# A change to a kernel

A Trainium2 kernel in raw Bass for eight cores. Each change is traced through the code before it is run; then its result is given, and at the end why.

## The reference

~~~python
import numpy as np
import jax
import jax.numpy as jnp
def _softmax(x, axis=-1):
    return jax.nn.softmax(x, axis=axis)
def _gelu(x):
    return jax.nn.gelu(x, approximate=True)
def _silu(x):
    return jax.nn.silu(x)
def _sigmoid(x):
    return jax.nn.sigmoid(x)
def _layernorm(x, axis=-1, eps=1e-05):
    m = jnp.mean(x, axis=axis, keepdims=True)
    v = jnp.var(x, axis=axis, keepdims=True)
    return (x - m) / jnp.sqrt(v + eps)
def _scatter_add(tgt, idx, src, axis=0):
    return tgt.at[idx].add(src)
def _segment_sum(src, seg, n):
    return jax.ops.segment_sum(src, seg, n)
kernel_name = 'mk_adj_resnorm_d1_adj_r2_dd10dc'
def setup_inputs(seed: int=0):
    np.random.seed(seed)
    _w = jnp.asarray
    def _rec_inputs():
        import jax
        import jax.numpy as jnp
        _gk = jax.random.key(seed)
        x = -0.0005207 + 1.001 * jax.random.normal(jax.random.fold_in(_gk, 1), (8192, 128), jnp.float32)
        _w = (1.0 + jnp.arange(8192, dtype=jnp.float32)) ** (-0.5)
        _w = _w / _w.mean()
        _pij = jnp.clip(0.00195312 * _w[:, None] * _w[None, :], 0.0, 1.0)
        _a = jax.random.uniform(jax.random.fold_in(_gk, 2), (8192, 8192)) < _pij
        _a = jnp.logical_or(_a, jnp.eye(8192, dtype=bool))
        _af = _a.astype(jnp.float32)
        _af = _af * jax.random.uniform(jax.random.fold_in(_gk, 3), (8192, 8192), jnp.float32, 0.05, 1)
        adj = _af
        return (x, adj)
    x, adj = _rec_inputs()
    def _L0_gnn_setup():
        import jax, jax.numpy as jnp
        import numpy as np
        ALPHA = 0.1
        N, F = (8192, 128)
        key = jax.random.key(seed)
        k1, k2, k3 = jax.random.split(key, 3)
        x = jax.random.normal(k1, (N, F), dtype=jnp.float32)
        adj = jax.random.uniform(k2, (N, N), dtype=jnp.float32)
        h = jax.random.normal(k3, (N, F), dtype=jnp.float32)
        return {'x': x, 'adj': adj, 'h': h}
    _L0_gnn_all = _L0_gnn_setup()
    _L0_gnn_in = {k: v for k, v in _L0_gnn_all.items() if k in ('h',)}
    del _L0_gnn_all
    return {'x': x, 'adj': adj, 'L0_gnn_h': _L0_gnn_in['h']}
def reference(x, adj, L0_gnn_h):
    import jax
    import jax.numpy as jnp
    def _L0_gnn_ref(x, adj, h):
        import jax, jax.numpy as jnp
        import numpy as np
        ALPHA = 0.1
        N, F = (8192, 128)
        return (1.0 - ALPHA) * (adj @ x) + ALPHA * h
    x = _layernorm(x + _L0_gnn_ref(x, adj, L0_gnn_h), axis=-1)
    return x
_drawn_inputs = setup_inputs
def setup_inputs(seed=0):
    import zlib
    import numpy as np
    out = dict(_drawn_inputs(seed))
    spreads = {}
    factors = {}
    for name, (base, spread) in spreads.items():
        noise = np.random.default_rng([zlib.crc32(name.encode()), seed]).standard_normal(out[name].shape)
        drawn = base * np.exp(spread * noise) if base else spread * noise
        out[name] = jnp.asarray(drawn.astype(out[name].dtype))
    for name, factor in factors.items():
        out[name] = (out[name] * factor).astype(out[name].dtype)
    return out
~~~

## The kernel

This version passes the check below.

~~~python
from contextlib import ExitStack
import numpy as np
import concourse.bass as bass
from concourse import mybir
from concourse.alu_op_type import AluOpType as ALU
CORES = 8
P = 128
N = 8192
F = 128
C = 4
W = C * P
G = N // W // CORES
T = N // W
KS = N // P
HALVES = 2
PART = C // HALVES
HALF = PART * P
ALPHA = 0.1
KEEP = 1.0 - ALPHA
EPS = 1e-5
RAW_COLUMNS, HEAD_COLUMNS, REST_COLUMNS = 16384, 6144, 6144
PAIRED = [1] * 3 + [2] * 14 + [1] * 14
FIRST = [2] * 5 + [1] * 8
SECOND = [1] * 12
TAIL = [1] * 4
LAST_BLOCKS = 2
ALL_ROWS = (0, C)
def pieces_of(groups):
    pieces, next_k = [], [0] * G
    for gs, sizes, rows in groups:
        for size in sizes:
            pieces.append((gs, next_k[gs[0]], size, rows))
            for g in gs:
                next_k[g] += size
    return pieces, next_k
PIECES, REACHED = pieces_of([((0,), [1], ALL_ROWS), ((1,), [1], ALL_ROWS), ((0, 1), PAIRED, ALL_ROWS), ((0,), FIRST, ALL_ROWS),
                             ((1,), SECOND + TAIL, ALL_ROWS)])
assert REACHED == [KS, KS - LAST_BLOCKS]
BULK = len(PIECES) - len(TAIL)
PIECES += [((1,), KS - LAST_BLOCKS, LAST_BLOCKS, (0, PART))]
PIECES += [((1,), k, 1, (PART, C)) for k in range(KS - LAST_BLOCKS, KS)]
END_OF_HALF = [len(PIECES) - LAST_BLOCKS - 1, len(PIECES) - 1]
LAST_OF = [max(n for n in range(BULK) if g in PIECES[n][0]) for g in range(G)]
def columns(piece):
    gs, _, blocks, (row, row_end) = piece
    return blocks * len(gs) * (row_end - row) * P
ENDS = np.cumsum([columns(piece) for piece in PIECES]).tolist()
LOADS = []
for n, (gs, k, _, _) in enumerate(PIECES):
    if 0 in gs and k % C == 0:
        LOADS.append(("x", k // C))
    LOADS.append(("adj", n))
AT = {load: i for i, load in enumerate(LOADS)}
def around(sizes, ring_columns):
    places, over, at = [], [], 0
    for size in sizes:
        if at + size > ring_columns:
            at = 0
        meets = [n for n, place in enumerate(places) if place.start < at + size and at < place.stop]
        over.append(max(meets, default=-1) + 1)
        places.append(slice(at, at + size))
        at += size
    return places, over
LOAD_SIZES = [C * F if what == "x" else columns(PIECES[i]) for what, i in LOADS]
PIECE_SIZES = [columns(piece) for piece in PIECES]
RAW_PLACE, RAW_NEEDS = around(LOAD_SIZES, RAW_COLUMNS)
HEAD_PLACE, HEAD_NEEDS = around(PIECE_SIZES, HEAD_COLUMNS)
REST_PLACE, REST_NEEDS = around(PIECE_SIZES, REST_COLUMNS)
assert max(HEAD_NEEDS + REST_NEEDS) <= END_OF_HALF[0]
COPY_AFTER, TURN_AFTER, VAR_AFTER, HALF_STD_AFTER, NEWTON_AFTER, NEWTON_STEPS = 4, 5, 7, 10, 10, 4
LOW_PARTS = [0, PART]
RESIDUAL_AT = [5 + 3 * g for g in range(G)]
SPLIT_AT = [at + 2 for at in RESIDUAL_AT]
LAY_AT = [at + 3 for at in SPLIT_AT]
def build(nc, x, adj, h, out):
    fp32, fp32r = mybir.dt.float32, mybir.dt.float32r
    ACT = mybir.ActivationFunctionType
    with ExitStack() as ctx:
        def sbuf(name, shape, dtype=fp32):
            return ctx.enter_context(nc.sbuf_tensor(name, shape, dtype))
        def psum(name):
            return ctx.enter_context(nc.psum_tensor(name, [P, W], fp32))
        def sem(name):
            return ctx.enter_context(nc.semaphore(name))
        raw = sbuf("raw", [P, RAW_COLUMNS])
        head = sbuf("head", [P, HEAD_COLUMNS], fp32r)
        rest = sbuf("rest", [P, REST_COLUMNS], fp32r)
        x_head = sbuf("x_head", [P, KS * F], fp32r)
        x_rest = sbuf("x_rest", [P, KS * F], fp32r)
        identity = sbuf("identity", [P, P])
        identity_r = sbuf("identity_r", [P, P], fp32r)
        residual = sbuf("residual", [P, G, C * F])
        residual_head = sbuf("residual_head", [P, G, C * F], fp32r)
        residual_rest = sbuf("residual_rest", [P, G, C * F], fp32r)
        y_t = sbuf("y_t", [P, W])
        last_t = sbuf("last_t", [P, W])
        centered = sbuf("centered", [P, C * F])
        normed = sbuf("normed", [P, G, C * F])
        stats = sbuf("stats", [P, G, C, 6])
        mean_var = sbuf("mean_var", [P, G, C, 2])
        minus_mean = sbuf("minus_mean", [P, G, C])
        eps_quarter = sbuf("eps_quarter", [P, 1])
        unused_root = sbuf("unused_root", [P, 1])
        half_std = sbuf("half_std", [P, G, C])
        inverse = sbuf("inverse", [P, G, C])
        ratio = sbuf("ratio", [P, G, C])
        std = sbuf("std", [P, G, C])
        rstd = sbuf("rstd", [P, G, C])
        acc = [psum(f"acc_{g}") for g in range(G)]
        tail = [psum(f"tail_{part}") for part in range(HALVES)]
        rows = [[psum(f"rows_{g}_{part}") for part in range(HALVES)] for g in range(G)]
        landed = {load: sem(f"{load[0]}_landed_{load[1]}") for load in LOADS}
        h_landed = sem("h_landed")
        head_ready = sem("head_ready")
        rest_ready = sem("rest_ready")
        piece_used = sem("piece_used")
        residual_steps = sem("residual_steps")
        residual_head_ready = sem("residual_head_ready")
        residual_rest_ready = sem("residual_rest_ready")
        y_t_ready = sem("y_t_ready")
        tail_ready = sem("tail_ready")
        last_t_ready = sem("last_t_ready")
        rows_ready = sem("rows_ready")
        stats_ready = sem("stats_ready")
        var_ready = sem("var_ready")
        minus_mean_ready = sem("minus_mean_ready")
        half_std_ready = sem("half_std_ready")
        centered_ready = sem("centered_ready")
        std_steps = sem("std_steps")
        rstd_ready = sem("rstd_ready")
        low_normed = [sem(f"low_normed_{g}") for g in range(G)]
        high_normed = [sem(f"high_normed_{g}") for g in range(G)]
        stored = sem("stored")
        zeroed = sem("zeroed")
        identity_ready = sem("identity_ready")
        identity_r_ready = sem("identity_r_ready")
        eps_ready = sem("eps_ready")
        block = ctx.enter_context(nc.Block())
        def raw_of(load):
            return raw[:, RAW_PLACE[AT[load]]]
        def head_of(load):
            what, i = load
            return x_head[:, i * C * F:(i + 1) * C * F] if what == "x" else head[:, HEAD_PLACE[i]]
        def rest_of(load):
            what, i = load
            return x_rest[:, i * C * F:(i + 1) * C * F] if what == "x" else rest[:, REST_PLACE[i]]
        def rows_of(g, c):
            return rows[g][c // PART][:, c % PART * F:(c % PART + 1) * F]
        @block.sync
        def _(sp):
            for load in LOADS:
                what, i = load
                if RAW_NEEDS[AT[load]]:
                    sp.wait_ge(rest_ready, RAW_NEEDS[AT[load]])
                if what == "x":
                    source = x[i]
                else:
                    source = adj[P * (ENDS[i] - columns(PIECES[i])):P * ENDS[i]].rearrange("(p w) -> p w", p=P)
                sp.dma_start(raw_of(load), source).then_inc(landed[load], 16)
                if load == ("adj", 3):
                    sp.dma_start(residual[:, :, :], h).then_inc(h_landed, 16)
            for g in range(G):
                if LOW_PARTS[g]:
                    sp.wait_ge(low_normed[g], 1)
                sp.wait_ge(high_normed[g], 1)
                sp.dma_start(out[:, g, :], normed[:, g, :]).then_inc(stored, 16)
            sp.wait_ge(stored, 16 * G)
        @block.gpsimd
        def _(pool):
            nc.gpsimd.memset(eps_quarter[:, :], EPS / 4).then_inc(eps_ready, 1)
            nc.gpsimd.memset(identity[:, :], 0.0).then_inc(zeroed, 1)
            pool.wait_ge(zeroed, 1)
            nc.gpsimd.affine_select(out=identity[:, :], in_=identity[:, :], compare_op=ALU.not_equal,
                                    fill=1.0, base=0, pattern=[[-1, P]],
                                    channel_multiplier=1).then_inc(identity_ready, 1)
        @block.scalar
        def _(act):
            def copy_acc(g):
                act.wait_ge(piece_used, LAST_OF[g] + 1)
                if g > 0:
                    act.wait_ge(rows_ready, HALVES * g)
                nc.scalar.activation(y_t[:, :], acc[g][:, :], ACT.Copy, scale=KEEP).then_inc(y_t_ready, 1)
            def make_half_std(g):
                act.wait_ge(var_ready, g + 1)
                nc.scalar.activation(half_std[:, g, :], mean_var[:, g, :, 1], ACT.Sqrt, scale=0.25,
                                     bias=eps_quarter[:, :]).then_inc(half_std_ready, 1)
            def center(g):
                act.wait_ge(minus_mean_ready, g + 1)
                if g > 0:
                    act.wait_ge(high_normed[g - 1], 1)
                for c in range(LOW_PARTS[g], C):
                    last = nc.scalar.activation(centered[:, c * F:(c + 1) * F], rows_of(g, c),
                                                ACT.Identity, bias=minus_mean[:, g, c:c + 1])
                last.then_inc(centered_ready, 1)
            def scale(g):
                act.wait_ge(centered_ready, g + 1)
                act.wait_ge(rstd_ready, g + 1)
                for c in range(LOW_PARTS[g], C):
                    last = nc.scalar.activation(normed[:, g, c * F:(c + 1) * F], centered[:, c * F:(c + 1) * F],
                                                ACT.Copy, scale=rstd[:, g, c:c + 1])
                last.then_inc(high_normed[g], 1)
            def split_residual(g):
                act.wait_ge(residual_steps, 2 * (g + 1))
                nc.scalar.copy(residual_head[:, g, :], residual[:, g, :]).then_inc(residual_head_ready, 1)
            act.wait_ge(eps_ready, 1)
            nc.scalar.activation(unused_root[:, :], eps_quarter[:, :], ACT.Sqrt)
            act.wait_ge(identity_ready, 1)
            nc.scalar.copy(identity_r[:, :], identity[:, :]).then_inc(identity_r_ready, 1)
            for load in LOADS:
                what, i = load
                if what == "adj":
                    for g in range(G):
                        if i == SPLIT_AT[g]:
                            split_residual(g)
                        if g < G - 1 and i == LAST_OF[g] + COPY_AFTER:
                            copy_acc(g)
                        if g < G - 1 and i == LAST_OF[g] + HALF_STD_AFTER:
                            make_half_std(g)
                act.wait_ge(landed[load], 16)
                if what == "adj" and HEAD_NEEDS[i]:
                    act.wait_ge(piece_used, HEAD_NEEDS[i])
                nc.scalar.copy(head_of(load), raw_of(load)).then_inc(head_ready, 1)
            copy_acc(G - 1)
            for g in range(G - 1):
                center(g)
            for g in range(G - 1):
                scale(g)
            make_half_std(G - 1)
            center(G - 1)
            scale(G - 1)
        @block.vector
        def _(dve):
            def make_residual(g):
                own = slice(g * C * F, (g + 1) * C * F)
                dve.wait_ge(h_landed, 16)
                dve.wait_ge(rest_ready, AT["x", g] + 1)
                nc.vector.scalar_tensor_tensor(out=residual[:, g, :], in0=residual[:, g, :], scalar=ALPHA,
                                               in1=x_rest[:, own].bitcast(fp32), op0=ALU.mult,
                                               op1=ALU.add).then_inc(residual_steps, 1)
                dve.wait_ge(residual_steps, 2 * g + 1)
                nc.vector.tensor_tensor(residual[:, g, :], residual[:, g, :], x_head[:, own].bitcast(fp32),
                                        ALU.add).then_inc(residual_steps, 1)
            def split_residual(g):
                dve.wait_ge(residual_head_ready, g + 1)
                nc.vector.tensor_tensor(residual_rest[:, g, :], residual[:, g, :],
                                        residual_head[:, g, :].bitcast(fp32),
                                        ALU.subtract).then_inc(residual_rest_ready, 1)
            def make_var(g):
                for c in range(C):
                    if c % PART == 0:
                        dve.wait_ge(rows_ready, HALVES * g + c // PART + 1)
                    nc.vector.bn_stats(stats[:, g, c, :], rows_of(g, c)).then_inc(stats_ready, 1)
                for c in range(C):
                    dve.wait_ge(stats_ready, C * g + c + 1)
                    last = nc.vector.bn_aggr(mean_var[:, g, c, :], stats[:, g, c, :])
                last.then_inc(var_ready, 1)
                dve.wait_ge(var_ready, g + 1)
                nc.vector.tensor_scalar(minus_mean[:, g, :], mean_var[:, g, :, 0], -1.0, None,
                                        ALU.mult).then_inc(minus_mean_ready, 1)
            def newton(g, step):
                if step == 0:
                    dve.wait_ge(half_std_ready, g + 1)
                    nc.vector.reciprocal(inverse[:, g, :], half_std[:, g, :]).then_inc(std_steps, 1)
                if step == 1:
                    dve.wait_ge(std_steps, 3 * g + 1)
                    nc.vector.scalar_tensor_tensor(out=ratio[:, g, :], in0=mean_var[:, g, :, 1], scalar=EPS,
                                                   in1=inverse[:, g, :], op0=ALU.add,
                                                   op1=ALU.mult).then_inc(std_steps, 1)
                if step == 2:
                    dve.wait_ge(std_steps, 3 * g + 2)
                    nc.vector.scalar_tensor_tensor(out=std[:, g, :], in0=ratio[:, g, :], scalar=0.25,
                                                   in1=half_std[:, g, :], op0=ALU.mult,
                                                   op1=ALU.add).then_inc(std_steps, 1)
                if step == 3:
                    dve.wait_ge(std_steps, 3 * g + 3)
                    nc.vector.reciprocal(rstd[:, g, :], std[:, g, :]).then_inc(rstd_ready, 1)
            def make_normed(g):
                dve.wait_ge(rstd_ready, g + 1)
                for c in range(LOW_PARTS[g]):
                    last = nc.vector.tensor_scalar(normed[:, g, c * F:(c + 1) * F], rows_of(g, c),
                                                   mean_var[:, g, c, 0:1], rstd[:, g, c:c + 1],
                                                   ALU.subtract, ALU.mult)
                last.then_inc(low_normed[g], 1)
            for load in LOADS:
                what, i = load
                if what == "adj":
                    for g in range(G):
                        if i == RESIDUAL_AT[g]:
                            make_residual(g)
                        if i == SPLIT_AT[g] + 1:
                            split_residual(g)
                        if g < G - 1 and i == LAST_OF[g] + VAR_AFTER:
                            make_var(g)
                        if g < G - 1 and 0 <= i - LAST_OF[g] - NEWTON_AFTER < NEWTON_STEPS:
                            newton(g, i - LAST_OF[g] - NEWTON_AFTER)
                dve.wait_ge(landed[load], 16)
                dve.wait_ge(head_ready, AT[load] + 1)
                if what == "adj" and REST_NEEDS[i]:
                    dve.wait_ge(piece_used, REST_NEEDS[i])
                nc.vector.tensor_tensor(rest_of(load), raw_of(load), head_of(load).bitcast(fp32),
                                        ALU.subtract).then_inc(rest_ready, 1)
            dve.wait_ge(y_t_ready, G)
            for part in range(HALVES):
                half = slice(part * HALF, (part + 1) * HALF)
                dve.wait_ge(tail_ready, part + 1)
                nc.vector.scalar_tensor_tensor(out=last_t[:, half], in0=tail[part][:, 0:HALF], scalar=KEEP,
                                               in1=y_t[:, half], op0=ALU.mult, op1=ALU.add).then_inc(last_t_ready, 1)
            make_var(G - 1)
            for step in range(NEWTON_STEPS):
                newton(G - 1, step)
            for g in range(G):
                if LOW_PARTS[g]:
                    make_normed(g)
        @block.tensor
        def _(pe):
            def sums(i):
                gs, _, _, (row, row_end) = PIECES[i]
                if i < BULK:
                    return [(acc[g][:, :], slice(n * W, (n + 1) * W)) for n, g in enumerate(gs)]
                parts = range(row // PART, row_end // PART)
                return [(tail[part][:, 0:HALF], slice(n * HALF, (n + 1) * HALF)) for n, part in enumerate(parts)]
            def multiply(i, x_parts, moving):
                _, first, blocks, _ = PIECES[i]
                width = columns(PIECES[i]) // blocks
                opens = first == 0 or i == BULK
                closes = i in LAST_OF or i in END_OF_HALF
                for j in range(blocks):
                    for x_part in x_parts:
                        for bank, cols in sums(i):
                            last = nc.tensor.matmul(
                                bank, x_part[:, (first + j) * F:(first + j + 1) * F],
                                moving[:, j * width + cols.start:j * width + cols.stop],
                                start=(opens and j == 0 and len(x_parts) == 2 and x_part is x_head),
                                stop=(closes and j == blocks - 1 and len(x_parts) == 1))
                return last
            def multiply_heads(i):
                gs, first, _, _ = PIECES[i]
                pe.wait_ge(head_ready, AT["adj", i] + 1)
                if 0 in gs and first % C == 0:
                    pe.wait_ge(rest_ready, AT["x", first // C] + 1)
                multiply(i, (x_head, x_rest), head[:, HEAD_PLACE[i]])
            def multiply_rests(i):
                pe.wait_ge(rest_ready, AT["adj", i] + 1)
                last = multiply(i, (x_head,), rest[:, REST_PLACE[i]])
                last.then_inc(tail_ready if i in END_OF_HALF else piece_used, 1)
            def lay_residual(g):
                if g == 0:
                    pe.wait_ge(identity_r_ready, 1)
                pe.wait_ge(residual_head_ready, g + 1)
                pe.wait_ge(residual_rest_ready, g + 1)
                for part in range(HALVES):
                    half = slice(part * PART * F, (part + 1) * PART * F)
                    nc.tensor.matmul(rows[g][part][:, 0:PART * F], identity_r[:, :], residual_head[:, g, half],
                                     start=True, stop=False)
                    nc.tensor.matmul(rows[g][part][:, 0:PART * F], identity_r[:, :], residual_rest[:, g, half],
                                     start=False, stop=False)
            def turn(g, source):
                for c in range(C):
                    if g == G - 1 and c % PART == 0:
                        pe.wait_ge(last_t_ready, c // PART + 1)
                    last = nc.tensor.matmul(rows_of(g, c), source[:, c * P:(c + 1) * P], identity[:, :],
                                            start=False, stop=(c % PART == PART - 1))
                    if c % PART == PART - 1:
                        last.then_inc(rows_ready, 1)
            pe.wait_ge(identity_ready, 1)
            for i in range(len(PIECES)):
                for g in range(G - 1):
                    if i == LAST_OF[g] + TURN_AFTER:
                        pe.wait_ge(y_t_ready, g + 1)
                        turn(g, y_t)
                if i < len(PIECES) - 1:
                    multiply_heads(i)
                if i > 0:
                    multiply_rests(i - 1)
                if i in LAY_AT:
                    lay_residual(LAY_AT.index(i))
            multiply_heads(len(PIECES) - 1)
            multiply_rests(len(PIECES) - 1)
            turn(G - 1, last_t)
def kernel(x, adj, L0_gnn_h):
    import concourse.bacc as bacc
    from concourse.bass_utils import run_bass_kernel_spmd
    x, adj, h = (np.asarray(a) for a in (x, adj, L0_gnn_h))
    adj_blocks = adj.reshape(CORES, G, P, C, T, P, C)
    x_tiles = x.reshape(T, P, C * F)
    h_blocks = h.reshape(CORES, G, P, C * F)
    arrays = []
    for core in range(CORES):
        order = [(core * G + t) % T for t in range(T)]
        turned = adj_blocks[core][:, :, :, order].transpose(3, 5, 4, 0, 2, 1).reshape(KS, P, G, C, P)
        pieces = [turned[k:k + blocks, :, gs[0]:gs[-1] + 1, row:row_end].transpose(1, 0, 2, 3, 4).ravel()
                  for gs, k, blocks, (row, row_end) in PIECES]
        arrays.append({
            "x": np.ascontiguousarray(x_tiles[order]),
            "adj": np.concatenate(pieces),
            "h": np.ascontiguousarray(h_blocks[core].transpose(1, 0, 2)),
        })
    nc = bacc.Bacc("TRN2", target_bir_lowering=False, num_devices=1)
    fp32 = mybir.dt.float32
    args = [nc.dram_tensor(name, a.shape, fp32, kind="ExternalInput").ap() for name, a in arrays[0].items()]
    out = nc.dram_tensor("out", (P, G, C * F), fp32, kind="ExternalOutput").ap()
    build(nc, *args, out)
    results = run_bass_kernel_spmd(nc, arrays, core_ids=list(range(CORES))).results
    return np.concatenate([r["out"].transpose(1, 0, 2).reshape(G * W, F) for r in results])
~~~

## The check

Each version is built for the chip and then run in the instruction-level simulator with its race detector on. The run must end, and the outputs must be finite and agree with the reference within bounds. A version can fail by a data race, a semaphore race, a deadlock, NaN or inf, wrong values, a read of memory that it has not written, or a refusal by the build. The simulator fills memory that was never written with NaN and refuses most reads of bytes that still belong to an earlier tile. The race detector takes semaphore waits and drains, with what follows from them, as order. Queue order serves between TensorE's matmuls and transposes, except in the row-tile case below; on another engine it does not order a compute instruction's write after an earlier compute instruction's read, whatever the distance. It also counts as data races, when nothing orders them, two engines on one PSUM bank and 32-partition quadrant, reads included; two matmuls from different row tiles of one tiling mode into one bank and quadrant; and two Pool instructions in which different Q7 cores both read or both write the same 16 partitions, the cores being counted from each operand's start partition. A wait on an engine's compute instruction covers its earlier compute instructions. Most reads of SBUF or PSUM bytes last written under another tensor's name are refused, padding included.

## Change 1, to the kernel above

~~~diff
--- before.py
+++ after.py
@@ -21,26 +21,26 @@
 RAW_COLUMNS, HEAD_COLUMNS, REST_COLUMNS = 16384, 6144, 6144
 PAIRED = [1] * 3 + [2] * 14 + [1] * 14
 FIRST = [2] * 5 + [1] * 8
-SECOND = [1] * 12
-TAIL = [1] * 4
-LAST_BLOCKS = 2
+HALF_FROM = 1 + sum(PAIRED)
+DIRECT = [KS - 2, KS - 1]
+HALF_SIZES = [[2] * 9, [2] * 7 + [1] * 2]
 ALL_ROWS = (0, C)
+ROWS_OF_HALF = [(0, PART), (PART, C)]
 def pieces_of(groups):
-    pieces, next_k = [], [0] * G
-    for gs, sizes, rows in groups:
+    pieces = []
+    for gs, k, sizes, rows in groups:
         for size in sizes:
-            pieces.append((gs, next_k[gs[0]], size, rows))
-            for g in gs:
-                next_k[g] += size
-    return pieces, next_k
-PIECES, REACHED = pieces_of([((0,), [1], ALL_ROWS), ((1,), [1], ALL_ROWS), ((0, 1), PAIRED, ALL_ROWS), ((0,), FIRST, ALL_ROWS),
-                             ((1,), SECOND + TAIL, ALL_ROWS)])
-assert REACHED == [KS, KS - LAST_BLOCKS]
-BULK = len(PIECES) - len(TAIL)
-PIECES += [((1,), KS - LAST_BLOCKS, LAST_BLOCKS, (0, PART))]
-PIECES += [((1,), k, 1, (PART, C)) for k in range(KS - LAST_BLOCKS, KS)]
-END_OF_HALF = [len(PIECES) - LAST_BLOCKS - 1, len(PIECES) - 1]
+            pieces.append((gs, k, size, rows))
+            k += size
+    return pieces
+PIECES = pieces_of([((0,), 0, [1], ALL_ROWS), ((1,), 0, [1], ALL_ROWS), ((0, 1), 1, PAIRED, ALL_ROWS),
+                    ((0,), HALF_FROM, FIRST, ALL_ROWS)])
+BULK = len(PIECES)
+PIECES += pieces_of([((1,), HALF_FROM, sizes, rows) for sizes, rows in zip(HALF_SIZES, ROWS_OF_HALF)])
+OPENS_HALF = [BULK, BULK + len(HALF_SIZES[0])]
+END_OF_HALF = [BULK + len(HALF_SIZES[0]) - 1, len(PIECES) - 1]
 LAST_OF = [max(n for n in range(BULK) if g in PIECES[n][0]) for g in range(G)]
+assert HALF_FROM + sum(FIRST) == HALF_FROM + sum(HALF_SIZES[0]) == HALF_FROM + sum(HALF_SIZES[1]) + len(DIRECT) == KS
 def columns(piece):
     gs, _, blocks, (row, row_end) = piece
     return blocks * len(gs) * (row_end - row) * P
@@ -50,6 +50,8 @@
     if 0 in gs and k % C == 0:
         LOADS.append(("x", k // C))
     LOADS.append(("adj", n))
+RINGED = len(LOADS)
+LOADS += [("direct", n) for n in range(len(DIRECT))]
 AT = {load: i for i, load in enumerate(LOADS)}
 def around(sizes, ring_columns):
     places, over, at = [], [], 0
@@ -61,17 +63,19 @@
         places.append(slice(at, at + size))
         at += size
     return places, over
-LOAD_SIZES = [C * F if what == "x" else columns(PIECES[i]) for what, i in LOADS]
+LOAD_SIZES = [C * F if what == "x" else columns(PIECES[i]) for what, i in LOADS[:RINGED]]
 PIECE_SIZES = [columns(piece) for piece in PIECES]
 RAW_PLACE, RAW_NEEDS = around(LOAD_SIZES, RAW_COLUMNS)
 HEAD_PLACE, HEAD_NEEDS = around(PIECE_SIZES, HEAD_COLUMNS)
 REST_PLACE, REST_NEEDS = around(PIECE_SIZES, REST_COLUMNS)
-assert max(HEAD_NEEDS + REST_NEEDS) <= END_OF_HALF[0]
 COPY_AFTER, TURN_AFTER, VAR_AFTER, HALF_STD_AFTER, NEWTON_AFTER, NEWTON_STEPS = 4, 5, 7, 10, 10, 4
-LOW_PARTS = [0, PART]
+ROWS_T_AFTER, HALF_TURN_AFTER, HALF_VAR_AFTER, HALF_HALF_STD_AFTER, HALF_NEWTON_AFTER, CENTER_AFTER = 3, 4, 6, 8, 8, 6
+UNITS = [(0, 0, C), (1, 0, PART), (1, PART, C)]
+BY_ACT = [C, 0, 1]
 RESIDUAL_AT = [5 + 3 * g for g in range(G)]
 SPLIT_AT = [at + 2 for at in RESIDUAL_AT]
 LAY_AT = [at + 3 for at in SPLIT_AT]
+DIRECT_COLUMNS = PART * P
 def build(nc, x, adj, h, out):
     fp32, fp32r = mybir.dt.float32, mybir.dt.float32r
     ACT = mybir.ActivationFunctionType
@@ -92,9 +96,11 @@
         residual = sbuf("residual", [P, G, C * F])
         residual_head = sbuf("residual_head", [P, G, C * F], fp32r)
         residual_rest = sbuf("residual_rest", [P, G, C * F], fp32r)
-        y_t = sbuf("y_t", [P, W])
+        y_t = sbuf("y_t", [P, G, W])
         last_t = sbuf("last_t", [P, W])
-        centered = sbuf("centered", [P, C * F])
+        direct = sbuf("direct", [P, len(DIRECT), DIRECT_COLUMNS])
+        x_direct = sbuf("x_direct", [P, len(DIRECT) * F])
+        centered = sbuf("centered", [P, G, C * F])
         normed = sbuf("normed", [P, G, C * F])
         stats = sbuf("stats", [P, G, C, 6])
         mean_var = sbuf("mean_var", [P, G, C, 2])
@@ -117,19 +123,19 @@
         residual_steps = sem("residual_steps")
         residual_head_ready = sem("residual_head_ready")
         residual_rest_ready = sem("residual_rest_ready")
-        y_t_ready = sem("y_t_ready")
-        tail_ready = sem("tail_ready")
+        y_t_ready = [sem(f"y_t_ready_{g}") for g in range(G)]
+        x_direct_ready = sem("x_direct_ready")
         last_t_ready = sem("last_t_ready")
-        rows_ready = sem("rows_ready")
+        rows_ready = [sem(f"rows_ready_{u}") for u in range(len(UNITS))]
         stats_ready = sem("stats_ready")
         var_ready = sem("var_ready")
         minus_mean_ready = sem("minus_mean_ready")
         half_std_ready = sem("half_std_ready")
-        centered_ready = sem("centered_ready")
+        centered_ready = [sem(f"centered_ready_{u}") for u in range(len(UNITS))]
         std_steps = sem("std_steps")
         rstd_ready = sem("rstd_ready")
-        low_normed = [sem(f"low_normed_{g}") for g in range(G)]
-        high_normed = [sem(f"high_normed_{g}") for g in range(G)]
+        normed_by_dve = [sem(f"normed_by_dve_{u}") for u in range(len(UNITS))]
+        normed_by_act = [sem(f"normed_by_act_{u}") for u in range(len(UNITS))]
         stored = sem("stored")
         zeroed = sem("zeroed")
         identity_ready = sem("identity_ready")
@@ -146,9 +152,18 @@
             return x_rest[:, i * C * F:(i + 1) * C * F] if what == "x" else rest[:, REST_PLACE[i]]
         def rows_of(g, c):
             return rows[g][c // PART][:, c % PART * F:(c % PART + 1) * F]
+        def chunks_of(u):
+            g, low, high = UNITS[u]
+            return slice(low, high)
+        def by_dve(u):
+            g, low, high = UNITS[u]
+            return range(low, high - BY_ACT[u])
+        def by_act(u):
+            g, low, high = UNITS[u]
+            return range(high - BY_ACT[u], high)
         @block.sync
         def _(sp):
-            for load in LOADS:
+            for load in LOADS[:RINGED]:
                 what, i = load
                 if RAW_NEEDS[AT[load]]:
                     sp.wait_ge(rest_ready, RAW_NEEDS[AT[load]])
@@ -159,12 +174,17 @@
                 sp.dma_start(raw_of(load), source).then_inc(landed[load], 16)
                 if load == ("adj", 3):
                     sp.dma_start(residual[:, :, :], h).then_inc(h_landed, 16)
-            for g in range(G):
-                if LOW_PARTS[g]:
-                    sp.wait_ge(low_normed[g], 1)
-                sp.wait_ge(high_normed[g], 1)
-                sp.dma_start(out[:, g, :], normed[:, g, :]).then_inc(stored, 16)
-            sp.wait_ge(stored, 16 * G)
+            for n in range(len(DIRECT)):
+                start = P * (ENDS[-1] + n * DIRECT_COLUMNS)
+                source = adj[start:start + P * DIRECT_COLUMNS].rearrange("(p w) -> p w", p=P)
+                sp.dma_start(direct[:, n, :], source).then_inc(landed["direct", n], 16)
+            for u, (g, low, high) in enumerate(UNITS):
+                if len(by_dve(u)):
+                    sp.wait_ge(normed_by_dve[u], 1)
+                if len(by_act(u)):
+                    sp.wait_ge(normed_by_act[u], 1)
+                sp.dma_start(out[:, g, low * F:high * F], normed[:, g, low * F:high * F]).then_inc(stored, 16)
+            sp.wait_ge(stored, 16 * len(UNITS))
         @block.gpsimd
         def _(pool):
             nc.gpsimd.memset(eps_quarter[:, :], EPS / 4).then_inc(eps_ready, 1)
@@ -177,28 +197,25 @@
         def _(act):
             def copy_acc(g):
                 act.wait_ge(piece_used, LAST_OF[g] + 1)
-                if g > 0:
-                    act.wait_ge(rows_ready, HALVES * g)
-                nc.scalar.activation(y_t[:, :], acc[g][:, :], ACT.Copy, scale=KEEP).then_inc(y_t_ready, 1)
-            def make_half_std(g):
-                act.wait_ge(var_ready, g + 1)
-                nc.scalar.activation(half_std[:, g, :], mean_var[:, g, :, 1], ACT.Sqrt, scale=0.25,
-                                     bias=eps_quarter[:, :]).then_inc(half_std_ready, 1)
-            def center(g):
-                act.wait_ge(minus_mean_ready, g + 1)
-                if g > 0:
-                    act.wait_ge(high_normed[g - 1], 1)
-                for c in range(LOW_PARTS[g], C):
-                    last = nc.scalar.activation(centered[:, c * F:(c + 1) * F], rows_of(g, c),
-                                                ACT.Identity, bias=minus_mean[:, g, c:c + 1])
-                last.then_inc(centered_ready, 1)
-            def scale(g):
-                act.wait_ge(centered_ready, g + 1)
-                act.wait_ge(rstd_ready, g + 1)
-                for c in range(LOW_PARTS[g], C):
-                    last = nc.scalar.activation(normed[:, g, c * F:(c + 1) * F], centered[:, c * F:(c + 1) * F],
+                nc.scalar.activation(y_t[:, g, :], acc[g][:, :], ACT.Copy, scale=KEEP).then_inc(y_t_ready[g], 1)
+            def make_half_std(u):
+                g = UNITS[u][0]
+                act.wait_ge(var_ready, u + 1)
+                nc.scalar.activation(half_std[:, g, chunks_of(u)], mean_var[:, g, chunks_of(u), 1], ACT.Sqrt,
+                                     scale=0.25, bias=eps_quarter[:, :]).then_inc(half_std_ready, 1)
+            def center(u, c):
+                g = UNITS[u][0]
+                act.wait_ge(minus_mean_ready, u + 1)
+                nc.scalar.activation(centered[:, g, c * F:(c + 1) * F], rows_of(g, c), ACT.Identity,
+                                     bias=minus_mean[:, g, c:c + 1]).then_inc(centered_ready[u], 1)
+            def scale(u):
+                g = UNITS[u][0]
+                act.wait_ge(centered_ready[u], len(by_act(u)))
+                act.wait_ge(rstd_ready, u + 1)
+                for c in by_act(u):
+                    last = nc.scalar.activation(normed[:, g, c * F:(c + 1) * F], centered[:, g, c * F:(c + 1) * F],
                                                 ACT.Copy, scale=rstd[:, g, c:c + 1])
-                last.then_inc(high_normed[g], 1)
+                last.then_inc(normed_by_act[u], 1)
             def split_residual(g):
                 act.wait_ge(residual_steps, 2 * (g + 1))
                 nc.scalar.copy(residual_head[:, g, :], residual[:, g, :]).then_inc(residual_head_ready, 1)
@@ -206,28 +223,29 @@
             nc.scalar.activation(unused_root[:, :], eps_quarter[:, :], ACT.Sqrt)
             act.wait_ge(identity_ready, 1)
             nc.scalar.copy(identity_r[:, :], identity[:, :]).then_inc(identity_r_ready, 1)
-            for load in LOADS:
+            for load in LOADS[:RINGED]:
                 what, i = load
                 if what == "adj":
                     for g in range(G):
                         if i == SPLIT_AT[g]:
                             split_residual(g)
-                        if g < G - 1 and i == LAST_OF[g] + COPY_AFTER:
+                        if i == LAST_OF[g] + COPY_AFTER:
                             copy_acc(g)
-                        if g < G - 1 and i == LAST_OF[g] + HALF_STD_AFTER:
-                            make_half_std(g)
+                    if i == LAST_OF[0] + HALF_STD_AFTER:
+                        make_half_std(0)
+                    if i == END_OF_HALF[0] + HALF_HALF_STD_AFTER:
+                        make_half_std(1)
+                    if i >= END_OF_HALF[0] + CENTER_AFTER:
+                        center(0, i - END_OF_HALF[0] - CENTER_AFTER)
                 act.wait_ge(landed[load], 16)
                 if what == "adj" and HEAD_NEEDS[i]:
                     act.wait_ge(piece_used, HEAD_NEEDS[i])
                 nc.scalar.copy(head_of(load), raw_of(load)).then_inc(head_ready, 1)
-            copy_acc(G - 1)
-            for g in range(G - 1):
-                center(g)
-            for g in range(G - 1):
-                scale(g)
-            make_half_std(G - 1)
-            center(G - 1)
-            scale(G - 1)
+            scale(0)
+            make_half_std(2)
+            for c in by_act(2):
+                center(2, c)
+            scale(2)
         @block.vector
         def _(dve):
             def make_residual(g):
@@ -245,43 +263,53 @@
                 nc.vector.tensor_tensor(residual_rest[:, g, :], residual[:, g, :],
                                         residual_head[:, g, :].bitcast(fp32),
                                         ALU.subtract).then_inc(residual_rest_ready, 1)
-            def make_var(g):
-                for c in range(C):
-                    if c % PART == 0:
-                        dve.wait_ge(rows_ready, HALVES * g + c // PART + 1)
+            def make_rows_t(part):
+                half = slice(part * HALF, (part + 1) * HALF)
+                dve.wait_ge(y_t_ready[1], 1)
+                dve.wait_ge(piece_used, END_OF_HALF[part] + 1)
+                nc.vector.scalar_tensor_tensor(out=last_t[:, half], in0=tail[part][:, 0:HALF], scalar=KEEP,
+                                               in1=y_t[:, 1, half], op0=ALU.mult, op1=ALU.add).then_inc(last_t_ready, 1)
+            def make_var(u):
+                g, low, high = UNITS[u]
+                dve.wait_ge(rows_ready[u], (high - low) // PART)
+                for c in range(low, high):
                     nc.vector.bn_stats(stats[:, g, c, :], rows_of(g, c)).then_inc(stats_ready, 1)
-                for c in range(C):
+                for c in range(low, high):
                     dve.wait_ge(stats_ready, C * g + c + 1)
                     last = nc.vector.bn_aggr(mean_var[:, g, c, :], stats[:, g, c, :])
                 last.then_inc(var_ready, 1)
-                dve.wait_ge(var_ready, g + 1)
-                nc.vector.tensor_scalar(minus_mean[:, g, :], mean_var[:, g, :, 0], -1.0, None,
+                dve.wait_ge(var_ready, u + 1)
+                nc.vector.tensor_scalar(minus_mean[:, g, chunks_of(u)], mean_var[:, g, chunks_of(u), 0], -1.0, None,
                                         ALU.mult).then_inc(minus_mean_ready, 1)
-            def newton(g, step):
+            def newton(u, step):
+                g, own = UNITS[u][0], chunks_of(u)
                 if step == 0:
-                    dve.wait_ge(half_std_ready, g + 1)
-                    nc.vector.reciprocal(inverse[:, g, :], half_std[:, g, :]).then_inc(std_steps, 1)
+                    dve.wait_ge(half_std_ready, u + 1)
+                    nc.vector.reciprocal(inverse[:, g, own], half_std[:, g, own]).then_inc(std_steps, 1)
                 if step == 1:
-                    dve.wait_ge(std_steps, 3 * g + 1)
-                    nc.vector.scalar_tensor_tensor(out=ratio[:, g, :], in0=mean_var[:, g, :, 1], scalar=EPS,
-                                                   in1=inverse[:, g, :], op0=ALU.add,
+                    dve.wait_ge(std_steps, 3 * u + 1)
+                    nc.vector.scalar_tensor_tensor(out=ratio[:, g, own], in0=mean_var[:, g, own, 1], scalar=EPS,
+                                                   in1=inverse[:, g, own], op0=ALU.add,
                                                    op1=ALU.mult).then_inc(std_steps, 1)
                 if step == 2:
-                    dve.wait_ge(std_steps, 3 * g + 2)
-                    nc.vector.scalar_tensor_tensor(out=std[:, g, :], in0=ratio[:, g, :], scalar=0.25,
-                                                   in1=half_std[:, g, :], op0=ALU.mult,
+                    dve.wait_ge(std_steps, 3 * u + 2)
+                    nc.vector.scalar_tensor_tensor(out=std[:, g, own], in0=ratio[:, g, own], scalar=0.25,
+                                                   in1=half_std[:, g, own], op0=ALU.mult,
                                                    op1=ALU.add).then_inc(std_steps, 1)
                 if step == 3:
-                    dve.wait_ge(std_steps, 3 * g + 3)
-                    nc.vector.reciprocal(rstd[:, g, :], std[:, g, :]).then_inc(rstd_ready, 1)
-            def make_normed(g):
-                dve.wait_ge(rstd_ready, g + 1)
-                for c in range(LOW_PARTS[g]):
+                    dve.wait_ge(std_steps, 3 * u + 3)
+                    nc.vector.reciprocal(rstd[:, g, own], std[:, g, own]).then_inc(rstd_ready, 1)
+            def make_normed(u):
+                g = UNITS[u][0]
+                dve.wait_ge(rstd_ready, u + 1)
+                if len(by_act(u)):
+                    dve.wait_ge(centered_ready[u], len(by_act(u)))
+                for c in by_dve(u):
                     last = nc.vector.tensor_scalar(normed[:, g, c * F:(c + 1) * F], rows_of(g, c),
                                                    mean_var[:, g, c, 0:1], rstd[:, g, c:c + 1],
                                                    ALU.subtract, ALU.mult)
-                last.then_inc(low_normed[g], 1)
-            for load in LOADS:
+                last.then_inc(normed_by_dve[u], 1)
+            for load in LOADS[:RINGED]:
                 what, i = load
                 if what == "adj":
                     for g in range(G):
@@ -289,44 +317,47 @@
                             make_residual(g)
                         if i == SPLIT_AT[g] + 1:
                             split_residual(g)
-                        if g < G - 1 and i == LAST_OF[g] + VAR_AFTER:
-                            make_var(g)
-                        if g < G - 1 and 0 <= i - LAST_OF[g] - NEWTON_AFTER < NEWTON_STEPS:
-                            newton(g, i - LAST_OF[g] - NEWTON_AFTER)
+                    if i == LAST_OF[0] + VAR_AFTER:
+                        make_var(0)
+                    if 0 <= i - LAST_OF[0] - NEWTON_AFTER < NEWTON_STEPS:
+                        newton(0, i - LAST_OF[0] - NEWTON_AFTER)
+                    if i == END_OF_HALF[0] + ROWS_T_AFTER:
+                        make_rows_t(0)
+                    if i == END_OF_HALF[0] + HALF_VAR_AFTER:
+                        make_var(1)
+                    if i >= END_OF_HALF[0] + HALF_NEWTON_AFTER:
+                        newton(1, i - END_OF_HALF[0] - HALF_NEWTON_AFTER)
                 dve.wait_ge(landed[load], 16)
+                if load == ("x", DIRECT[0] // C):
+                    nc.vector.tensor_scalar(x_direct[:, :], raw_of(load)[:, DIRECT[0] % C * F:], KEEP, None,
+                                            ALU.mult).then_inc(x_direct_ready, 1)
                 dve.wait_ge(head_ready, AT[load] + 1)
                 if what == "adj" and REST_NEEDS[i]:
                     dve.wait_ge(piece_used, REST_NEEDS[i])
                 nc.vector.tensor_tensor(rest_of(load), raw_of(load), head_of(load).bitcast(fp32),
                                         ALU.subtract).then_inc(rest_ready, 1)
-            dve.wait_ge(y_t_ready, G)
-            for part in range(HALVES):
-                half = slice(part * HALF, (part + 1) * HALF)
-                dve.wait_ge(tail_ready, part + 1)
-                nc.vector.scalar_tensor_tensor(out=last_t[:, half], in0=tail[part][:, 0:HALF], scalar=KEEP,
-                                               in1=y_t[:, half], op0=ALU.mult, op1=ALU.add).then_inc(last_t_ready, 1)
-            make_var(G - 1)
+            make_rows_t(1)
+            for step in range(END_OF_HALF[1] + 1 - END_OF_HALF[0] - HALF_NEWTON_AFTER, NEWTON_STEPS):
+                newton(1, step)
+            make_normed(1)
+            make_var(2)
             for step in range(NEWTON_STEPS):
-                newton(G - 1, step)
-            for g in range(G):
-                if LOW_PARTS[g]:
-                    make_normed(g)
+                newton(2, step)
+            make_normed(2)
         @block.tensor
         def _(pe):
             def sums(i):
                 gs, _, _, (row, row_end) = PIECES[i]
                 if i < BULK:
-                    return [(acc[g][:, :], slice(n * W, (n + 1) * W)) for n, g in enumerate(gs)]
-                parts = range(row // PART, row_end // PART)
-                return [(tail[part][:, 0:HALF], slice(n * HALF, (n + 1) * HALF)) for n, part in enumerate(parts)]
+                    return [(acc[g][:, :], slice(n * W, (n + 1) * W), i == LAST_OF[g]) for n, g in enumerate(gs)]
+                return [(tail[row // PART][:, 0:HALF], slice(0, HALF), i in END_OF_HALF)]
             def multiply(i, x_parts, moving):
                 _, first, blocks, _ = PIECES[i]
                 width = columns(PIECES[i]) // blocks
-                opens = first == 0 or i == BULK
-                closes = i in LAST_OF or i in END_OF_HALF
+                opens = first == 0 or i in OPENS_HALF
                 for j in range(blocks):
                     for x_part in x_parts:
-                        for bank, cols in sums(i):
+                        for bank, cols, closes in sums(i):
                             last = nc.tensor.matmul(
                                 bank, x_part[:, (first + j) * F:(first + j + 1) * F],
                                 moving[:, j * width + cols.start:j * width + cols.stop],
@@ -342,7 +373,7 @@
             def multiply_rests(i):
                 pe.wait_ge(rest_ready, AT["adj", i] + 1)
                 last = multiply(i, (x_head,), rest[:, REST_PLACE[i]])
-                last.then_inc(tail_ready if i in END_OF_HALF else piece_used, 1)
+                last.then_inc(piece_used, 1)
             def lay_residual(g):
                 if g == 0:
                     pe.wait_ge(identity_r_ready, 1)
@@ -354,29 +385,37 @@
                                      start=True, stop=False)
                     nc.tensor.matmul(rows[g][part][:, 0:PART * F], identity_r[:, :], residual_rest[:, g, half],
                                      start=False, stop=False)
-            def turn(g, source):
-                for c in range(C):
-                    if g == G - 1 and c % PART == 0:
-                        pe.wait_ge(last_t_ready, c // PART + 1)
+            def turn(u, source):
+                g, low, high = UNITS[u]
+                for c in range(low, high):
                     last = nc.tensor.matmul(rows_of(g, c), source[:, c * P:(c + 1) * P], identity[:, :],
-                                            start=False, stop=(c % PART == PART - 1))
+                                            start=False, stop=(c % PART == PART - 1), is_transpose=True)
                     if c % PART == PART - 1:
-                        last.then_inc(rows_ready, 1)
+                        last.then_inc(rows_ready[u], 1)
+            def multiply_direct(n):
+                pe.wait_ge(landed["direct", n], 16)
+                for c in range(PART, C):
+                    nc.tensor.matmul(rows_of(1, c), direct[:, n, (c - PART) * P:(c - PART + 1) * P],
+                                     x_direct[:, n * F:(n + 1) * F], start=False, stop=False)
             pe.wait_ge(identity_ready, 1)
             for i in range(len(PIECES)):
-                for g in range(G - 1):
-                    if i == LAST_OF[g] + TURN_AFTER:
-                        pe.wait_ge(y_t_ready, g + 1)
-                        turn(g, y_t)
-                if i < len(PIECES) - 1:
-                    multiply_heads(i)
+                if i == LAST_OF[0] + TURN_AFTER:
+                    pe.wait_ge(y_t_ready[0], 1)
+                    turn(0, y_t[:, 0, :])
+                if i == END_OF_HALF[0] + HALF_TURN_AFTER:
+                    pe.wait_ge(last_t_ready, 1)
+                    turn(1, last_t)
+                multiply_heads(i)
                 if i > 0:
                     multiply_rests(i - 1)
                 if i in LAY_AT:
                     lay_residual(LAY_AT.index(i))
-            multiply_heads(len(PIECES) - 1)
+            pe.wait_ge(x_direct_ready, 1)
+            multiply_direct(0)
             multiply_rests(len(PIECES) - 1)
-            turn(G - 1, last_t)
+            multiply_direct(1)
+            pe.wait_ge(last_t_ready, HALVES)
+            turn(2, last_t)
 def kernel(x, adj, L0_gnn_h):
     import concourse.bacc as bacc
     from concourse.bass_utils import run_bass_kernel_spmd
@@ -390,6 +429,7 @@
         turned = adj_blocks[core][:, :, :, order].transpose(3, 5, 4, 0, 2, 1).reshape(KS, P, G, C, P)
         pieces = [turned[k:k + blocks, :, gs[0]:gs[-1] + 1, row:row_end].transpose(1, 0, 2, 3, 4).ravel()
                   for gs, k, blocks, (row, row_end) in PIECES]
+        pieces += [turned[k, :, 1, PART:C].ravel() for k in DIRECT]
         arrays.append({
             "x": np.ascontiguousarray(x_tiles[order]),
             "adj": np.concatenate(pieces),
~~~

### Trace

1. Hunks in order.
   - Piece tables: SECOND, TAIL and LAST_BLOCKS give way to HALF_FROM, DIRECT, HALF_SIZES, OPENS_HALF and END_OF_HALF.
   - LOADS: two "direct" loads are added past RINGED. Ring tables cover only LOADS[:RINGED], and one assert is gone.
   - New schedule constants, UNITS and BY_ACT.
   - SBUF: y_t and centered gain a G axis; direct and x_direct are new.
   - Semaphores: several become per g or per unit. tail_ready is gone and x_direct_ready is new.
   - SP: direct DMAs and three stores by unit.
   - ACT: copy_acc, half_std, center and scale move to units and new loop places.
   - DVE: make_rows_t, per-unit variance and newton, x_direct, make_normed.
   - PE: closes per bank, piece_used on every piece, turn with is_transpose=True, multiply_direct, new waits.
   - Host: two direct blocks are appended to adj.

2. Piece arithmetic. sum(PAIRED) = 3 + 28 + 14 = 45, so HALF_FROM = 46. FIRST sums to 18, giving 64. HALF_SIZES[0] sums to 18, and [1] sums to 16 plus 2 direct. The assert holds. BULK = 2 + 31 + 13 = 46, LAST_OF = [45, 32], OPENS_HALF = [46, 55], END_OF_HALF = [54, 63], and there are 64 pieces. Group 1 is covered by acc[1] for k 0..45, tail[0] for k 46..63, tail[1] for k 46..61, and direct for k 62, 63. No block is missing or doubled.

3. Are the direct data laid out properly? The host gives `turned[k, :, 1, PART:C].ravel()`, which is [p, c, row], 256 columns per partition. SP reads from `P * (ENDS[-1] + n * DIRECT_COLUMNS)`, where the concatenation places it. x_direct takes columns `DIRECT[0] % C * F:` = 256.. of x tile 15, which are k = 62 and 63. That load exists because FIRST reaches k = 60 as a start (48, 52, 56, 60). The product is scaled by KEEP once. The values agree with the algebra.

4. Can the raw slot of x 15 be overwritten while x_direct is being made? The tensor_scalar precedes the rest subtraction on DVE, and a reuse of the raw slot by SP would wait on rest_ready from that later instruction. A wait on an engine's compute instruction covers its earlier compute instructions, so the read is ordered. PE has `pe.wait_ge(x_direct_ready, 1)` and the landed wait per direct block.

5. SBUF in bytes per partition.
   - raw 65536, head and rest 49152, x_head and x_rest 65536: 180224.
   - identities 1024, residual trio 12288: 193536.
   - y_t 4096, last_t 2048, direct 2048, x_direct 1024, centered 4096, normed 4096: 210944.
   - stats 192, mean_var 64, six arrays of 32, two of 4: 456. Total 211400.

   The Trainium skill's SBUF page puts the usable space at about 208 KiB, or 212992. About 1,400 bytes remain; rounding of a dozen small tensors to 32 bytes would take well under that. PSUM stays at 2 + 2 + 4 = 8 banks.

6. Semaphore count: 64 adj, 16 x and 2 direct landings are 82, plus some 35 others, below the 256 on the core, of which some are reserved.

7. Order of the inserted steps.
   - ACT: copy_acc(1) at i=36 waits piece_used 33, supplied by PE at i=33. copy_acc(0) at 49 waits 46, supplied at PE i=46.
   - PE turn(0) at 50 needs the ACT step at 49. DVE make_var(0) at 52 needs two rows_ready[0] increments, given by c=1 and c=3.
   - ACT half_std(0) at 55; DVE newton(0) at 55..58.
   - DVE make_rows_t(0) at 57 waits piece_used 55, given by rests(54) at PE i=55, which needs heads up to 55 and rests up to 54.
   - PE turn(1) at 58 waits last_t_ready 1, made before the rest of 57.
   - DVE make_var(1) at 60, ACT half_std(1) at 62, newton(1) steps 0 and 1 at 62 and 63. The tail range starts at 63 + 1 - 54 - 8 = 2, so steps 2 and 3 follow.
   - center(0, c) at 60..63 gives c = 0..3, four increments, matching len(by_act(0)) = 4.

   Every wait looks back to an earlier place; no cycle appears.

8. Does the removed ring assert matter? It protected against END_OF_HALF pieces not incrementing piece_used. Now `last.then_inc(piece_used, 1)` serves all 64, so counts match piece numbers. Half pieces are 512 or 256 columns in a 6144 ring, so a needed count lies well behind the current piece.

9. Do shared counters stay unambiguous? stats_ready for unit 1 waits 5, 6 and unit 2 waits 7, 8. std_steps advances three per unit, with newton(0) ended at 58 before newton(1). var_ready, half_std_ready, minus_mean_ready and rstd_ready rise once per unit from one engine each. No other engine can satisfy these early.

10. PSUM bank sharing. rows[1][1] is read by both engines in unit 2: ACT centers c=3 and DVE norms c=2. ACT waits minus_mean_ready 3, after bn_stats. DVE has `dve.wait_ge(centered_ready[u], len(by_act(u)))` = 1 before its read. The pair is ordered. For unit 0, by_dve is empty and ACT alone reads rows[0] after make_var(0). While DVE norms rows[1][0], PE writes rows[1][1], another bank. make_rows_t(0) reads tail[0] while PE writes tail[1].

11. Flags. OPENS_HALF starts tail[0] at 46 and tail[1] at 55, each once, on x_head at j=0. acc[1] closes at 32 and acc[0] at 45. rows[1] is opened by lay_residual at 13; direct and turn use start=False afterwards, so their data should be added where bits are set.

12. The fp32 transpose is the open question: does `is_transpose=True` with start=False add to the residual? Source, identity and output are all fp32, so the input-dtype output rule is met; data is stationary and identity moving, as the engine page describes. The PSUM page confines "never accumulates" to 1- and 2-byte elements and says an fp32 transpose sets its bits. On the fp32 add itself the Trainium skill does not speak plainly for trn2, though its exception for narrow elements points to ordinary flags. If the write overwrote, the residual and direct sums would be lost. This is a remaining risk, not a proven fault.

13. Stores and reads. Each unit stores its own normed columns after normed_by_dve or normed_by_act, both for unit 2; unit 0 waits only on ACT and unit 1 only on DVE. The final count is 48. inverse, ratio, std and rstd slices are written per unit before reading. last_t half 1 is written before `pe.wait_ge(last_t_ready, HALVES)`.

14. Weighing: no race, cycle, missing block or overflow was found. The riskiest new PSUM access is the split read of rows[1][1], closed by the centered_ready wait. The accumulating fp32 transpose is the main doubt, with wrong values or a refusal as its consequence; the forecast is a pass.

Verdict before the run: it passes the check (chance of passing: 77 in 100).

### Result

The version passed the check. It also gave the right result on a Trainium2 chip.

## Why change 1 passed

A near version failed with a data race:

~~~text
PsumBankConflict: PSUM bank conflict (core 0): DVE READ(rows_1_1) and the earlier Activation READ(rows_1_1) both use PSUM bank 7, partitions 0-31, and nothing orders them: the earlier instruction is Activation instruction #98 and engine DVE is only synchronized with Activation instructions through #97.
Prior Instruction I-470 : ACT Activation wait:S[minus_mean_ready]>=3 out=[dt.float32@centered_set+896:[[1024, 128], [1, 128]]] in=[dt.float32@rows_1_1_set+128:[[512, 128], [1, 128]], dt.float32@minus_mean_set+7:[[8, 128], [1, 1]], 1, 0] func=ActivationFunctionType.Identity  update:S[centered_ready_2]++1
[cut]
~~~

From that version to this one:

~~~diff
--- before.py
+++ after.py
@@ -303,4 +303,6 @@
                 g = UNITS[u][0]
                 dve.wait_ge(rstd_ready, u + 1)
+                if len(by_act(u)):
+                    dve.wait_ge(centered_ready[u], len(by_act(u)))
                 for c in by_dve(u):
                     last = nc.vector.tensor_scalar(normed[:, g, c * F:(c + 1) * F], rows_of(g, c),
~~~

The tightest place is unit 2. `BY_ACT = [C, 0, 1]` splits chunks 2 and 3 of group 1: ACT centers c=3 while DVE norms c=2, and both read `rows[1][1]`, one PSUM bank. The rule is in the check: two engines on one bank and quadrant, reads included, need an order. The PSUM page gives the same rule for the chip.

DVE's only ACT wait after `make_var(2)` would be `half_std_ready` in `newton(2, 0)`. ACT issues `make_half_std(2)` before `center(2, c)`, and `rstd_ready` comes from DVE itself. The near version's message fits: the prior instruction I-470 reads `rows_1_1` at +128, waits `minus_mean_ready` >= 3 and updates `centered_ready_2`, while DVE is synchronized with ACT only through #97, one short of #98. The DVE instruction is not printed, but it can only be `make_normed(2)` at c=2: DVE's other reads of `rows_1_1` are the `bn_stats` of `make_var(2)`, which I-470's wait on `minus_mean_ready` already follows.

The added `dve.wait_ge(centered_ready[u], len(by_act(u)))` waits for 1 and closes it. In the other direction, ACT waits `minus_mean_ready` 3, after `bn_stats`. In the earlier kernel, `LOW_PARTS = [0, PART]` gave DVE `rows[1][0]` and ACT `rows[1][1]`, so the two norms were in different banks.

The trace in hindsight. The forecast was right. Step 10 decided it: it named the shared bank, both readers and the `centered_ready` wait. Step 7's "Every wait looks back to an earlier place" is false: `newton(0, 0)` at 55 and `newton(1, 0)` at 62 wait for `make_half_std` at the same places, 55 and 62. No cycle follows, because ACT issues those before its copy of that piece. Step 5's "a dozen small tensors" are ten; its total of 211400 holds.

Step 12's open doubt, the accumulating fp32 transpose, is settled by the right result on the chip; overwriting would have lost the residual.

To carry over. When a change splits the chunks of one PSUM bank between ACT and DVE, check that the later reader waits for the other engine's last read of that bank, not only for an earlier instruction on that engine's queue.
